# A change to a kernel

A Trainium2 kernel in Tile for eight cores. Each change is traced through the code before it is run; then its result is given, and at the end why.

## The inputs

From the reference program:

~~~python
kernel_name = 'mk_recurrent_d2_jaxref_r4_f5de78'
~~~

The reference program's inputs, by name, type and shape, before any split over the cores:

~~~text
L0_attn_x: bfloat16 [8, 512, 256]
L0_attn_w_qkv: bfloat16 [768, 256]
L0_attn_w_swiglu: bfloat16 [512, 256]
L0_attn_w_out: bfloat16 [256, 256]
L0_ffn_router_w1: bfloat16 [256, 128]
L0_ffn_router_w2: bfloat16 [128, 16]
L0_ffn_w1: bfloat16 [16, 256, 512]
L0_ffn_w2: bfloat16 [16, 256, 512]
L0_ffn_w3: bfloat16 [16, 512, 256]
L1_attn_ln_scale: bfloat16 [256]
L1_attn_ln_bias: bfloat16 [256]
L1_attn_wq: bfloat16 [256, 256]
L1_attn_wk: bfloat16 [256, 256]
L1_attn_wv: bfloat16 [256, 256]
L1_ffn_Wr: bfloat16 [256, 8]
L1_ffn_rb: bfloat16 [8]
L1_ffn_W1: bfloat16 [8, 256, 512]
L1_ffn_W2: bfloat16 [8, 512, 256]
L1_ffn_W3: bfloat16 [8, 256, 512]
L1_ffn_Ws1: bfloat16 [256, 512]
L1_ffn_Ws2: bfloat16 [512, 256]
L1_ffn_Ws3: bfloat16 [256, 512]
~~~

## The kernel

This version passes the check below. Parts that the changes do not touch are left out, as marked.

~~~python
import contextlib
import concourse.bass as bass
import concourse.tile as tile
from concourse import mybir
from concourse.libnrt import PhysicalAddress, logical_to_physical_core_id
from concourse.masks import make_identity
from concourse.replica_groups import get_dma_mask_from_physical
BF = mybir.dt.bfloat16
F32 = mybir.dt.float32
I32 = mybir.dt.int32
A = mybir.AluOpType
AF = mybir.ActivationFunctionType
AX = mybir.AxisListType
P = 128
# ... lines 15 to 25 left out
def kernel(tc, ins, outs):
    nc = tc.nc
    V, S, T, G, SP = nc.vector, nc.scalar, nc.tensor, nc.gpsimd, nc.sync
    out = outs[0]
    ins = {k: v[:] for k, v in ins.items()}
    with tc.sbuf_pool(name="const", bufs=1) as cp, tc.sbuf_pool(name="work", bufs=1) as wp, tc.sbuf_pool(name="we", bufs=8) as wep:
# ... lines 32 to 52 left out
        def load_pair(s1_, s2_, s3_):
            ts = []
            for nm, s_, pat in (("w1s", s1_, 0), ("w2s", s2_, 0), ("w3s", s3_, 1)):
                n = s_.shape[0]
                t_ = wep.tile([P, 2, 1024], BF, name=nm, tag=nm)
                if pat == 0:
                    v_ = t_[:, 0:n].rearrange("p e (k f) -> p e k f", k=2)
                else:
                    v_ = t_[:, 0:n].rearrange("p e (k f) -> p e k f", k=4)
                SP.dma_start(out=v_, in_=s_.rearrange("e (k p) f -> p e k f", p=P))
                ts.append(v_)
            return ts
        for q in range(8):
            e = slice(2 * q, 2 * q + 2)
            ew.append(load_pair(ins["L0_ffn_w1"][e], ins["L0_ffn_w2"][e], ins["L0_ffn_w3"][e]))
# ... lines 68 to 77 left out
        G.tensor_copy(lnTf[:], lnT[:])
# ... lines 79 to 88 left out
        ident = cp.tile([P, P], BF, name="ident")
        make_identity(nc, ident[:])
# ... lines 91 to 93 left out
        G.affine_select(
# ... lines 95 to 97 left out
        G.iota(iota1[:, 0, :], pattern=[[1, 64]], base=1, channel_multiplier=0, allow_small_or_imprecise_dtypes=True)
# ... lines 99 to 104 left out
        V.tensor_reduce(hmask[:], ident[:].rearrange("p (h d) -> p h d", d=16), AX.X, A.add)
        emask = cp.tile([P, 2], F32, name="emask")
        V.tensor_reduce(emask[:], hmask[:].rearrange("p (j t) -> p t j", t=2), AX.X, A.add)
        rev7 = cp.tile([1, 8], F32, name="rev7")
        G.iota(rev7[:], pattern=[[-1, 8]], base=7, channel_multiplier=0, allow_small_or_imprecise_dtypes=True)
# ... lines 110 to 112 left out
        def rsq(o, i):
            G.tensor_tensor(out=o, in0=i, in1=mhalf[:, 0 : i.shape[-1]], op=A.pow)
# ... lines 115 to 123 left out
        ) as rp:
# ... lines 125 to 127 left out
            with tc.manual_schedule(engines={mybir.EngineType.Activation, mybir.EngineType.PE}):
# ... lines 129 to 131 left out
                V.tensor_scalar(vv[:, 0:4], mv[:, :, 1], 1e-5, None, A.add)
                V.tensor_scalar(vv[:, 4:8], mv[:, :, 1], 1.0 + EPS, EPS * 1e-5, A.mult, A.add)
# ... lines 134 to 144 left out
                for k in range(2):
                    t = PS([P, 6, 128], BF)
                    for j in range(6):
                        T.transpose(t[:, j], wq_r[:, j, k * 128 : k * 128 + 128], ident[:])
                    S.copy(wqT[:, k], t[:].rearrange("p j c -> p (j c)"))
                xnT = W([P, 2, 512], BF, "xnT")
                t = PS([P, 2, 4, 128], BF)
                for i in range(4):
                    for k in range(2):
                        T.transpose(t[:, k, i], xn[:, i, k * 128 : k * 128 + 128], ident[:])
                V.tensor_copy(xnT[:].rearrange("p k c -> p (k c)"), t[:].rearrange("p k i c -> p (k i c)"))
                t = PS([P, 2, 4, 128], BF)
                for k in range(2):
                    for j in range(4):
                        T.transpose(t[:, k, j], wsg_r[:, j, k * 128 : k * 128 + 128], ident[:])
# ... lines 160 to 167 left out
                V.scalar_tensor_tensor(hs[:], hth[:], 1.0, hp[:], A.add, A.mult)
                lg = PS([64, 256])
                def logits():
                    t = PS([P, 2, 2, 128], BF)
                    for k in range(2):
                        for j in range(2):
                            T.transpose(t[:, k, j], wo_r[:, j, k * 128 : k * 128 + 128], ident[:])
# ... lines 175 to 188 left out
                G.tensor_scalar(ncc[:, :, 0], cc[:], -1.0, None, A.mult)
                G.tensor_copy(ncc[:, :, 1], cc[:])
                G.tensor_tensor(c2[:], ncc[:], ncc[:], A.mult)
                G.tensor_scalar(c2[:], c2[:], 1.0 / 256, None, A.mult)
                junk = W([P, 256], BF, "junk")
                qks = []
                for ii in range(2):
                    vps = PS([P, 2, 256])
                    s2 = slice(2 * ii, 2 * ii + 2)
                    for h in range(2):
                        i = 2 * ii + h
                        qk = PS([P, 2, 256])
                        qks.append(qk)
# ... lines 202 to 221 left out
                    for h in range(2):
                        i = 2 * ii + h
                        S.activation(vs[:, i], vps[:, h], AF.Copy, scale=cc[:, i : i + 1])
                    G.tensor_tensor(ssq[:, s2], ssq[:, s2], c2[:, s2], A.mult)
                    S.activation(lsq[:, s2], ssq[:, s2], AF.Ln, bias=cst[:, 1:2])
                    S.activation(rqk[:, s2], lsq[:, s2], AF.Exp, scale=-0.5)
                    G.tensor_tensor(rqk[:, s2], rqk[:, s2], ncc[:, s2], A.mult)
                cs = []
                for i in range(4):
                    S.activation(wkv[:, i, 0:256], qks[i][:, 1], AF.Exp, scale=rqk[:, i, 1:2])
                    G.tensor_tensor(wkv[:, i, 256:512], vs[:, i], wkv[:, i, 0:256], A.mult)
                    S.activation(eq[:, i], qks[i][:, 0], AF.Exp, scale=rqk[:, i, 0:1])
                def cumsum(i):
                    c = PS([P, 2, 256])
                    cs.append(c)
# ... lines 237 to 269 left out
                def denom(i):
                    den = rp.tile([P, 256], F32, name="den", tag="den", bufs=4)
                    S.activation(den[:], cs[i][:, 0], AF.Ln, bias=cst[:, 0:1])
                    kvs = rp.tile([P, 256], BF, name="kvs", tag="kvs", bufs=4)
                    S.copy(kvs[:], cs[i][:, 1])
                    G.tensor_tensor(den[:], den[:], lnq[:, i], A.add)
                    dens.append((den, kvs))
                def gated(i):
                    den, kvs = dens[i]
                    y1 = rp.tile([P, 256], BF, name="y1", tag="y1")
                    S.activation(y1[:], den[:], AF.Exp, scale=-1.0)
                    G.tensor_tensor(yy[:, i], kvs[:], y1[:], A.mult)
# ... lines 282 to 286 left out
                for j in range(2):
                    T.transpose(tmp_[:, j], mk[:, j * 128 : j * 128 + 128], ident[0:64, 0:64])
# ... lines 289 to 323 left out
                V.scalar_tensor_tensor(sm[:, 3:4], zz[:, 0:1], 1e-9, zz[:, 1:2], A.mult, A.add)
                V.tensor_copy(sm[0:32, 4:5], sm[32:64, 3:4])
                V.tensor_tensor(sm[0:32, 5:6], sm[0:32, 3:4], sm[0:32, 4:5], A.add)
# ... lines 327 to 332 left out
                def GA(hf):
                    for k in range(2):
# ... lines 335 to 345 left out
                        else:
                            S.copy(xeT[:, k, hf * 512 : hf * 512 + 512], g[:])
                ST = W([P, 8, 4, 128], BF, "ST")
                def STH(hf):
                    ts = [PS([P, 2, 4, 128], BF) for _ in range(2)]
                    for i in range(4):
                        for q in range(4):
                            T.transpose(
                                ts[q // 2][:, q % 2, i],
                                Sel[:, i, 8 * hf + 2 * q : 8 * hf + 2 * q + 2].rearrange("p e j -> p (e j)"),
                                ident[:],
# ... lines 357 to 376 left out
                def GU(q):
# ... lines 378 to 380 left out
                    for dst, ws in ((g, w1s), (u, w2s)):
                        for eo in range(2):
                            e = 2 * q + eo
                            for fb in range(4):
                                for k in range(2):
                                    T.matmul(
                                        dst[:, eo, fb],
# ... lines 388 to 392 left out
                    sg = rp.tile([P, 2, 4, 64], BF, name="sg0", tag="sg0")
                    S.activation(sg[:], g[:], AF.Silu)
                    hh = rp.tile([P, 2, 4, 64], BF, name="hh0", tag="hh0")
# ... lines 396 to 423 left out
                for j in range(2):
                    T.transpose(tmp2[:, j], wg[:, j * 128 : j * 128 + 128], ident[0:64, 0:64])
# ... lines 426 to 432 left out
                for i in range(4):
                    for k in range(2):
                        T.transpose(t[:, k, i], yy[:, i, k * 128 : k * 128 + 128], ident[:])
                S.copy(yT[:].rearrange("p k c -> p (k c)"), t[:].rearrange("p k i c -> p (k i c)"))
# ... lines 437 to 439 left out
                for fb in range(2):
# ... lines 441 to 446 left out
                    th = rp.tile([P, 512], BF, name="th5", tag="th5")
                    S.activation(th[:], g[:], AF.Silu)
                    V.tensor_tensor(zT[:, fb], th[:], u[:], A.mult)
                cmb = [PS([P, 2, 256]) for _ in range(2)]
# ... lines 451 to 459 left out
                for ii in range(2):
                    o = PS([P, 2, 256])
                    for h in range(2):
                        i = 2 * ii + h
                        for k in range(2):
                            T.matmul(o[:, h], zT[:, k, i * 128 : i * 128 + 128], woT[:, k], start=k == 0, stop=k == 1)
                    V.tensor_tensor(s0[:, 2 * ii : 2 * ii + 2], o[:], xn[:, 2 * ii : 2 * ii + 2], A.add)
# ... lines 467 to 474 left out
                x1 = wp.tile([P, 4, 256], F32, name="x1")
                sx = wp.tile([P, 4], F32, name="sx")
                sq = wp.tile([P, 4], F32, name="sq")
                for ii in range(2):
                    th = rp.tile([P, 2, 256], BF, name="th6", tag="th6")
                    S.activation(th[:], cmb[ii][:], AF.Silu)
                    b = rp.tile([P, 2, 256], BF, name="b6", tag="b6")
                    V.tensor_tensor(b[:], th[:], s0[:, 2 * ii : 2 * ii + 2], A.mult)
                    for h in range(2):
                        i = 2 * ii + h
                        V.scalar_tensor_tensor(
                            x1[:, i], b[:, h], 1.0, xt[:, i], A.mult, A.add, accum_out=sx[:, i : i + 1]
                        )
                S.preload_act_table_set("natural_log_exp_and_others")
                for i in range(3):
                    S.activation(junk[:], x1[:, i], AF.Square, accum_out=sq[:, i : i + 1])
                junk3 = W([P, 256], BF, "junk3")
                V.scalar_tensor_tensor(
                    junk3[:], x1[:, 3], 1.0, x1[:, 3], A.mult, A.mult, accum_out=sq[:, 3:4]
# ... lines 494 to 496 left out
        ) as rp, contextlib.ExitStack() as es:
            cur_pool[0] = wp1
            every = [wep.tile([P, 2, 1024], BF, name=nm, tag=nm) for nm in ("w1s", "w2s") * 2]
            again = [wep.tile([P, 2, 1024], BF, name="w3s", tag="w3s") for _ in range(4)]
            alert = W([P, 8], I32, "alert")
            G.memset(alert[:], 0)
# ... lines 503 to 511 left out
            xn2 = W([P, 4, 256], BF, "xn2")
# ... lines 513 to 515 left out
            va = W([P, 4, 16, 32], BF, "va")
            qm = W([P, 2, 2, 512], BF, "qm")
# ... lines 518 to 520 left out
            att = W([P, 4, 256], BF, "att")
            flgi = W([1, 32], I32, "flgi")
            G.memset(va[:], 1.0)
            with tc.psum_pool(name="psc", bufs=2) as pc, tc.psum_pool(name="psf", bufs=4) as pf:
                def PF(shape, dt=F32):
                    return pf.tile(shape, dt, name="pf", tag="pf")
                def expert(wts, chunks, fac, silu=False, late=0):
                    hT = rp.tile([P, 4, 512], BF, name="hT1", tag="hT1")
                    gs = {}
                    def gate(fb):
                        g = PF([P, 512])
                        for k in range(2):
                            T.matmul(g[:], wts[1][:, k, fb * 128 : fb * 128 + 128], x1T[:, k], start=k == 0, stop=k == 1)
                        th = rp.tile([P, 512], BF, name="th7", tag="th5")
                        if silu:
                            S.activation(th[:], g[:], AF.Silu)
                            a = th
                        else:
                            S.activation(th[:], g[:], AF.Tanh, scale=0.5)
                            if fb < late:
                                a = (th, g)
                            else:
                                a = rp.tile([P, 512], BF, name="a7", tag="a5")
                                V.scalar_tensor_tensor(a[:], th[:], 1.0, g[:], A.add, A.mult)
                        gs[fb] = a
                    def up(fb):
                        u = PF([P, 512])
                        for k in range(2):
                            T.matmul(u[:], wts[0][:, k, fb * 128 : fb * 128 + 128], x1T[:, k], start=k == 0, stop=k == 1)
                        if isinstance(gs[fb], tuple):
                            th, g = gs[fb]
                            gu = rp.tile([P, 512], BF, name="gu", tag="a5")
                            V.tensor_tensor(gu[:], g[:], u[:], A.mult)
                            G.scalar_tensor_tensor(hT[:, fb], th[:], 1.0, gu[:], A.add, A.mult)
                        else:
                            V.tensor_tensor(hT[:, fb], gs[fb][:], u[:], A.mult)
                    def down(i):
                        y = PF([P, 256])
# ... lines 559 to 562 left out
                        else:
                            V.scalar_tensor_tensor(yacc[:, i], y[:], fac(i), yacc[:, i], A.mult, A.add)
                    for fb in range(4):
                        chunks.append((0.53, lambda fb=fb: gate(fb)))
                        chunks.append((0.53, lambda fb=fb: up(fb)))
                    for i in range(4):
                        chunks.append((0.53, lambda i=i: down(i)))
                def max_attention():
                    with tc.For_i(0, 16, 1) as hh:
                        qh = rp.tile([16, 2, 512], BF, name="qh", tag="qh", bufs=1)
                        for a in range(2):
                            ps = PF([16, 512])
# ... lines 575 to 578 left out
                            V.tensor_copy(qh[:, a], ps[:])
                        for i in range(4):
                            ps = PF([P, 512])
                            T.matmul(ps[:], qh[:, 0, i * 128 : i * 128 + 128], qh[:, 1], start=True, stop=True)
                            nm = rp.tile([P, 4], F32, name="nm", tag="nm", bufs=1)
                            V.tensor_reduce(nm[:, 0:1], ps[:], AX.X, A.max)
                            V.tensor_scalar(nm[:, 1:2], nm[:, 0:1], -1.0 / 16, None, A.mult)
                            pr = rp.tile([P, 512], BF, name="pr", tag="pr", bufs=1)
# ... lines 587 to 590 left out
                            t = PF([P, 4, 128], BF)
                            for kt in range(4):
                                T.transpose(t[:, kt], pr[:, kt * 128 : kt * 128 + 128], ident[:])
                            pt = rp.tile([P, 4, 128], BF, name="pt", tag="pt", bufs=1)
                            V.tensor_copy(pt[:], t[:])
                            o = PF([P, 16])
                            for kt in range(4):
                                T.matmul(
                                    o[:],
                                    pt[:, kt],
                                    va[:, kt, bass.ds(hh, 1), 0:16].rearrange("p h d -> p (h d)"),
                                    start=kt == 0,
                                    stop=kt == 3,
                                )
                            V.tensor_scalar(att[:, i, bass.ds(hh * 16, 16)], o[:], nm[:, 3:4], None, A.mult)
# ... lines 606 to 612 left out
                V.tensor_scalar(vv1[:, 0:4], var1[:], 1e-5, None, A.add)
                V.tensor_scalar(vv1[:, 4:8], var1[:], 1.0 + 1e-6, 1e-11, A.mult, A.add)
                rr1 = W([P, 8], F32, "rr1")
                lr1 = W([P, 8], F32, "lr1")
                with tc.manual_schedule(engines={mybir.EngineType.Activation, mybir.EngineType.PE}):
# ... lines 618 to 621 left out
                    for i in range(4):
                        if i < 3:
                            V.tensor_scalar(
                                zn[:, i], x1[:, i], mean1[:, i : i + 1], rr1[:, 4 + i : 5 + i], A.subtract, A.mult
                            )
                        else:
                            S.activation(
                                zn[:, i], x1[:, i], AF.Identity, bias=nb[:, i : i + 1], scale=rr1[:, 4 + i : 5 + i]
                            )
                    for h in range(2):
                        tz = [PF([P, 2, 128], BF) for _ in range(2)]
                        for a in range(2):
                            for k in range(2):
                                T.transpose(tz[k][:, a], zn[:, 2 * h + a, k * 128 : k * 128 + 128], ident[:])
                        V.tensor_scalar(
# ... lines 637 to 641 left out
                            A.add,
# ... lines 643 to 651 left out
                    V.tensor_scalar(xn1[:, 3], x1[:, 3], mean1[:, 3:4], rr1[:, 3:4], A.subtract, A.mult)
                    def proj(g):
                        if g:
                            pk, pq = PF([P, 512]), PF([P, 512])
                            for ps, a in ((pk, 1), (pq, 0)):
                                for k in range(2):
                                    T.matmul(
                                        ps[:], wqk[:, a, k, g * 128 : g * 128 + 128], x2T[:, k], start=k == 0, stop=k == 1
                                    )
                            V.tensor_copy(kT[:, g], pk[:])
                            for a in range(2):
                                V.tensor_scalar(qm[:, g, a], pq[:], emask[:, a : a + 1], None, A.mult)
                            return
                        hs_ = [slice(0, 256), slice(256, 512)]
                        pks, pqs = [], []
                        for h in hs_:
                            pqs.append(PF([P, 256]))
                            pks.append(PF([P, 256]))
                            for ps, a in ((pqs[-1], 0), (pks[-1], 1)):
                                for k in range(2):
                                    T.matmul(ps[:], wqk[:, a, k, 0:128], x2T[:, k, h], start=k == 0, stop=k == 1)
                            V.tensor_scalar(qm[:, 0, 0, h], pqs[-1][:], emask[:, 0:1], None, A.mult)
                            if h.start == 0:
                                V.tensor_copy(kT[:, 0, h], pks[0][:])
                        V.tensor_copy(kT[:, 0, hs_[1]], pks[1][:])
                        for h, pq in zip(hs_, pqs):
                            V.tensor_scalar(qm[:, 0, 1, h], pq[:], emask[:, 1:2], None, A.mult)
                    proj(0)
# ... lines 680 to 695 stand in the diff
                            )
                        for a in range(2):
                            S.activation(pts[g, kt][:, 2 * a : 2 * a + 2], sc[a][:], AF.Exp, scale=1.0 / 16)
                    def pv(g):
                        oT = PF([P, 2, 256])
                        for par in range(2):
                            for kt in range(4):
# ... lines 703 to 718 stand in the diff
                            lambda: V.reciprocal(rd[:], t[:, :, :, 16:17]),
                            lambda: V.tensor_tensor(
                                att[:, q, cl].rearrange("p (h a d) -> p a h d", a=2, d=16),
                                t[:, :, :, 0:16],
# ... lines 723 to 729 stand in the diff
                        V.tensor_copy(os_[:], oT[:])
                        t = PF([P, 2, 2, 4, 32], BF)
                        for i in range(2):
                            for par in range(2):
                                T.transpose(
                                    t[:, i, par].rearrange("p h d -> p (h d)"),
                                    os_[:, par, i * 128 : i * 128 + 128],
# ... lines 737 to 791 stand in the diff
                                stages[0][n]()
                            if n:
                                stages[1][n - 1]()
                    def final_all():
                        fixed = W([P, 4, 256], BF, "fixed")
                        for ii in range(2):
                            sl = slice(2 * ii, 2 * ii + 2)
                            th = rp.tile([P, 2, 256], BF, name="th8", tag="th6")
                            S.activation(th[:], yacc[:, sl], AF.Silu, scale=2.0)
                            V.tensor_tensor(s1[:, sl], att[:, sl], xn2[:, sl], A.add)
                            b = rp.tile([P, 2, 256], BF, name="b8", tag="b6")
                            V.tensor_tensor(b[:], th[:], s1[:, sl], A.mult)
                            V.tensor_tensor(fixed[:, sl], b[:], x1[:, sl], A.add)
                        return fixed
                    LIMIT = 8 * 64 + 7
                    pieces = [(0, 256), (256, 128), (384, 128), (0, 512)]
                    def sem(r, p):
                        return cc_.sems[12 + r - 1 if p == 3 else 4 * p + r // 2]
                    def slot(r, p):
                        if p == 3:
                            return again[r // 2][:, r % 2]
                        t0, n = pieces[p]
                        return every[r // 2][:, r % 2, 2 * t0 : 2 * t0 + 2 * n]
                    def store(eng, r, p, ap):
                        t0, n = pieces[p]
                        eng.dma_start(
# ... lines 818 to 826 left out
                    def send(arm, r, p, src, dst=None):
                        phys = lambda k: logical_to_physical_core_id(arm.logical - r + k, arm.node_id_4)
                        pa = PhysicalAddress.from_phys(phys(0), node_id=arm.node_id_4)
                        cc_.remote_dma(
                            slot(r, p) if dst is None else dst,
# ... lines 832 to 847 left out
                    def send_first():
                        cc_.wait_entry_barrier(synchronizes=[e[:] for e in every + again] + [alert[:]])
                        half0 = mines[0][:, 0:2].rearrange("p i d -> p (i d)")
# ... lines 851 to 868 left out
                    steps = [(g, kt) for g in range(4) for kt in range(4)]
                    step(*steps[0])
                    def vproj(ii):
                        ps = PF([P, 2, 16, 16])
                        for h in range(2):
                            i = 2 * ii + h
# ... lines 875 to 882 left out
                        V.tensor_copy(va[:, 2 * ii : 2 * ii + 2, :, 0:16], ps[:])
                    tx = [PF([P, 4, 128], BF) for _ in range(2)]
                    for i in range(4):
                        for k in range(2):
                            T.transpose(tx[k][:, i], xn1[:, i, k * 128 : k * 128 + 128], ident[:])
# ... lines 888 to 891 left out
                    lp = PF([P, 4, 8])
# ... lines 893 to 898 left out
                    V.tensor_tensor(sel[:], raw[:], rbb[:].unsqueeze(1).to_broadcast([P, 4, 8]), A.add)
# ... lines 900 to 907 left out
                    def extremes():
                        tt = lambda o, a, b, op: G.tensor_tensor(o, a, b, op)
                        for a in range(2):
# ... lines 911 to 913 left out
                            else:
                                tt(y[:], qm[:, :, 0], qm[:, :, 1], A.add)
                                tt(x[:], y[:], y[:], A.mult)
                            for n in (256, 128):
                                tt(y[:, :, 0:n], x[:, :, 0:n], x[:, :, n : 2 * n], A.add)
                                tt(x[:, :, 0:n], y[:, :, 0:n], y[:, :, 0:n], A.mult)
                            tt(x[:, :, 0:64], x[:, :, 0:64], x[:, :, 64:128], A.add)
                            tt(fin[:, 2 * a : 2 * a + 2], x[:, :, 0:32], x[:, :, 32:64], A.add)
                        for n in (16, 8, 4, 2, 1):
                            tt(fin[:, :, 0:n], fin[:, :, 0:n], fin[:, :, n : 2 * n], A.add)
                        tt(pw[:], fin[:, :, 0], mhalf[:, 12:16], A.pow)
                        tt(pw[:, 2:4], pw[:, 0:2], pw[:, 2:4], A.mult)
                    def guard():
                        qkm = pw[:, 2:4]
                        bnd = PF([1, 2, 8])
# ... lines 929 to 933 left out
                        V.tensor_scalar(bm[:, 1:2], bm[:, 0:1], 1.0, None, A.add)
# ... lines 935 to 943 left out
                    G.memset(warn[:], 0)
# ... lines 945 to 949 left out
                    SlT = W([P, 4, 128], BF, "SlT")
# ... lines 951 to 960 left out
                    def slots():
# ... lines 962 to 969 left out
                        G.tensor_tensor(Slw[:], Sl[:], wsel[:, :, 2:4].unsqueeze(3).to_broadcast([P, 4, 2, 64]), A.mult)
                    def gather():
                        g = PF([P, 2, 128])
# ... lines 973 to 982 left out
                    def slot_weights():
                        t = PF([P, 4, 128], BF)
                        for i in range(4):
                            T.transpose(t[:, i], Slw[:, i].rearrange("p a c -> p (a c)"), ident[:])
                        V.tensor_copy(SlT[:], t[:])
                    C = {}
                    def cup(which):
                        u = PF([P, 4, 2, 64])
                        for a in range(2):
                            for fb in range(4):
                                for k in range(2):
                                    T.matmul(
                                        u[:, fb, a],
                                        rk[2 + a][which][:, k, fb * 128 : fb * 128 + 128],
                                        xg[:, k, 64 * a : 64 * a + 64],
                                        start=k == 0,
                                        stop=k == 1,
                                    )
                        if which:
                            th = rp.tile([P, 4, 2, 64], BF, name="th7", tag="th5")
                            S.activation(th[:], u[:], AF.Tanh, scale=0.5)
                            C["a"] = rp.tile([P, 4, 2, 64], BF, name="a7", tag="a5")
                            V.scalar_tensor_tensor(C["a"][:], th[:], 1.0, u[:], A.add, A.mult)
                        else:
                            C["h"] = W([P, 4, 2, 64], BF, "ch")
                            V.tensor_tensor(C["h"][:], C["a"][:], u[:], A.mult)
                    def cdown():
                        y = PF([P, 256])
                        for fb in range(4):
                            for a in range(2):
                                T.matmul(
                                    y[64 * a : 64 * a + 64],
                                    C["h"][:, fb, a],
                                    rk[2 + a][2][:, fb],
                                    start=fb == 0,
                                    stop=fb == 3,
# ... lines 1019 to 1029 stand in the diff
                        ts = [wep.tile([P, 2, 1024], BF, name=nm, tag=nm) for nm in ("w1s", "w2s", "w3s")]
                        res = []
                        for a, e in enumerate(es_):
                            vs_ = []
                            for t_, s_, n in zip(ts, ("W1", "W3", "W2"), (2, 2, 4)):
                                v_ = t_[:, a].rearrange("p (k f) -> p k f", k=n)
                                eng.dma_start(
                                    out=v_,
                                    in_=ins["L1_ffn_" + s_][bass.ds(e, 1)].rearrange("e (k p) f -> p (e k) f", p=P),
                                )
                                vs_.append(v_)
                            res.append(vs_)
                        return res
                    def routing():
                        cnt = PF([1, 32])
                        posp = PF([P, 4, 8])
                        T.matmul(cnt[:], ones[:, 0:1], mk1[:].rearrange("p i e -> p (i e)"), start=True, stop=True)
                        for i in range(4):
                            for j in range(i + 1):
                                T.matmul(
                                    posp[:, i], (tri if j == i else ones)[:], mk1[:, j], start=j == 0, stop=j == i
                                )
                        V.tensor_tensor(pos1[:], posp[:], mk1[:], A.mult)
                        key = W([1, 8], F32, "key")
                        V.tensor_reduce(key[:], cnt[:].rearrange("p (i e) -> p e i", e=8), AX.X, A.add)
                        V.scalar_tensor_tensor(key[:], key[:], 8.0, rev7[:], A.mult, A.add)
                        key8 = W([1, 8], F32, "key8")
                        V.max(key8[:], key[:])
                        R["key8"] = key8
                        V.tensor_copy(flgi[:, 0:8], key8[:])
                        V.tensor_scalar(flgi[:, 8:16], flgi[:, 0:8], 7, 7, A.bitwise_and, A.bitwise_xor)
                        _, idx = nc.values_load_multi_w_load_instructions(
                            flgi[:, 8:16], engines=[mybir.EngineType.SP, mybir.EngineType.DVE], min_val=0, max_val=7, skip_runtime_bounds_check_because=WHY
                        )
                        rk.extend(load_experts(idx[0:2]) + load_experts(idx[2:4]))
                        R["idx"] = idx
                    def weights():
                        tt = W([P, 4, 8], F32, "tt")
                        V.tensor_scalar(tt[:], mk1[:], 1.0, 1e30, A.subtract, A.mult)
                        V.tensor_tensor(tt[:], tt[:], raw[:], A.add)
                        m1 = W([P, 4], F32, "m1")
                        V.tensor_reduce(m1[:], tt[:], AX.X, A.max)
                        V.tensor_tensor(tt[:], tt[:], m1[:].unsqueeze(2).to_broadcast([P, 4, 8]), A.subtract)
                        p8 = W([P, 4, 8], F32, "p8")
                        S.activation(p8[:], tt[:], AF.Exp)
                        sm1 = W([P, 4], F32, "sm1")
                        V.tensor_reduce(sm1[:], p8[:], AX.X, A.add)
                        V.reciprocal(sm1[:], sm1[:])
                        V.tensor_scalar(sm1[:], sm1[:], 0.5, None, A.mult)
                        V.tensor_tensor(w8[:], p8[:], sm1[:].unsqueeze(2).to_broadcast([P, 4, 8]), A.mult)
                        pick(range(4))
                        slots()
                    ex = [[], [], []]
                    expert([w_[:, 0] for w_ in sw], ex[0], None)
                    for r in range(2):
# ... lines 1085 to 1093 stand in the diff
                    total = sum(c for c, _ in fills) + 3 * 1.5 + 1.06
                    for i in range(4):
                        G.tensor_tensor(xn2[:, i], zn[:, i], lnb[:, 0], A.mult)
                        G.tensor_tensor(xn2[:, i], xn2[:, i], lnb[:, 1], A.add)
# ... lines 1098 to 1103 stand in the diff
                        step(*s_)
                        if n == 11:
# ... lines 1106 to 1116 stand in the diff
                        while done < len(fills) and (n == 15 or spent + fills[done][0] / 2 < total * (n - 1) / 12.5):
                            fills[done][1]()
                            spent += fills[done][0]
                            done += 1
                            if done == n_first:
# ... lines 1122 to 1127 stand in the diff
                        fl = []
                        expert(wts, fl, fac, silu=True)
                        for _, f in fl:
                            f()
                    def overflow(r):
                        ov = rp.tile([P, 4], F32, name="ov", tag="ov")
                        V.tensor_scalar(ov[:], pr[:, :, r - 2], 64.0, 2.0, A.is_gt, A.mult)
# ... lines 1135 to 1141 stand in the diff
                            with tc.If(keys[2] > LIMIT):
                                overflow(2)
                                with tc.If(keys[3] > LIMIT):
                                    overflow(3)
                            with tc.If(keys[4] > 7):
                                _, R["idx"] = nc.values_load_multi_w_load_instructions(
                                    flgi[:, 8:16],
                                    engines=[mybir.EngineType.Pool, mybir.EngineType.DVE],
                                    min_val=0,
                                    max_val=7,
                                    skip_runtime_bounds_check_because=WHY,
                                )
                                pick(range(4, 8))
                                for r in (4, 6):
                                    for a, wts in enumerate(load_experts(R["idx"][r : r + 2], G)):
                                        run_expert(wts, lambda i, r=r + a: wsel[:, i, r : r + 1])
                            with tc.If(flags[0] > 0):
                                max_attention()
                                S.preload_act_table_set("silu_and_others")
                            fixed = final_all()
            which = load(alert[0:1, :], [mybir.EngineType.Pool])
            bad = load(flgi[:, 17:18], [mybir.EngineType.Pool])
            whole = fixed[:].rearrange("p i d -> p (i d)")
            three = [mybir.EngineType.Pool, mybir.EngineType.SP, mybir.EngineType.Activation]
            for arm in tc.SwitchCoreId(three, n=512):
                r = arm.logical % 8
                if r:
                    for p in (1, 2):
                        send(arm, r, p, mines[0][:, 1 + p])
                    with tc.If(bad[0] > LIMIT):
                        send(arm, r, 3, whole)
                else:
                    for p in (1, 2):
# ... lines 1175 to 1179 left out
                        store(S, 0, p, mines[0][:, 1 + p])
                    with tc.If(bad[0] > LIMIT):
                        store(G, 0, 3, whole)
                    for s in range(1, 8):
                        with tc.If(which[s] > LIMIT):
                            receive(arm, [s], 3)
                            store(G, s, 3, slot(s, 3))
~~~

## The check

Each version is built for the chip and then run in the instruction-level simulator with its race detector on. The run must end, and the outputs must be finite and agree with the reference within bounds. A version can fail by a data race, a semaphore race, a deadlock, NaN or inf, wrong values, a read of memory that it has not written, or a refusal by the build. The simulator fills memory that was never written with NaN and refuses most reads of bytes that still belong to an earlier tile. Tile gives a tile its slot at its first write; tiles of one tag take their slots in the order in which the code first writes them, while other ready work may be reordered; a deadlock over slots is found when the kernel is built. The race detector takes semaphore waits and drains, with what follows from them, as order. Queue order serves between TensorE's matmuls and transposes, except in the row-tile case below; on another engine it does not order a compute instruction's write after an earlier compute instruction's read, whatever the distance. It also counts as data races, when nothing orders them, two engines on one PSUM bank and 32-partition quadrant, reads included; two matmuls from different row tiles of one tiling mode into one bank and quadrant; and two Pool instructions in which different Q7 cores both read or both write the same 16 partitions, the cores being counted from each operand's start partition. A wait on an engine's compute instruction covers its earlier compute instructions. Most reads of SBUF or PSUM bytes last written under another tensor's name are refused, padding included.

## Change 1, to the kernel above

~~~diff
--- before.py
+++ after.py
@@ -680,16 +680,20 @@
                     for i in range(3):
                         G.tensor_scalar(xn1[:, i], x1[:, i], mean1[:, i : i + 1], rr1[:, i : i + 1], A.subtract, A.mult)
                     pts = {}
-                    groups = [(0, 0), (0, 1), (1, 0), (1, 1)]
                     def step(g, kt):
-                        qh, hg = groups[g]
                         pts[g, kt] = rp.tile([P, 4, 2, 256], BF, name="pts", tag="pts", bufs=6)
                         sc = [pc.tile([P, 2, 2, 256], F32, name="sc", tag="sc") for _ in range(2)]
-                        for h in range(4):
+                        for j in range(4 if g < 2 else 8):
+                            h = j % 4
+                            if g < 2:
+                                hg, cols, dst = g, slice(0, 256), sc[h // 2][:, h % 2]
+                            else:
+                                hg, cols = j // 4, slice(128 * g, 128 * g + 128)
+                                dst = sc[h // 2][:, h % 2, hg].rearrange("p (a q) -> p a q", a=2)
                             T.matmul(
-                                sc[h // 2][:, h % 2],
+                                dst,
                                 kT[32 * h : 32 * h + 32, hg, kt * 128 : kt * 128 + 128],
-                                qm[32 * h : 32 * h + 32, hg, :, 256 * qh : 256 * qh + 256],
+                                qm[32 * h : 32 * h + 32, hg, :, cols],
                                 start=True,
                                 stop=True,
                                 tile_position=(32 * h, 0),
@@ -703,16 +707,34 @@
                                 for h in range(4):
                                     T.matmul(
                                         oT[32 * h : 32 * h + 32, par],
-                                        va[:, kt, 8 * groups[g][1] + 2 * h + par],
+                                        va[:, kt, 8 * g + 2 * h + par],
                                         pts[g, kt][:, h, par],
                                         start=kt == 0,
                                         stop=kt == 3,
                                         tile_position=(0, 32 * h),
                                     )
                         return oT
-                    def attend(g, i, t):
-                        qh, hg = groups[g]
-                        q = 2 * qh + i
+                    def pvq(g):
+                        last = g == 3
+                        if last:
+                            banks = [[PF([P, 128]) for _ in range(2)] for _ in range(2)]
+                            oT = [[t_[:] for t_ in b_] for b_ in banks]
+                        else:
+                            banks = [PF([P, 2, 128]) for _ in range(2)]
+                            oT = [[t_[:, par] for par in range(2)] for t_ in banks]
+                        for a, b, c in [(x, y, z) for x in range(4 if last else 2) for y in range(2) for z in range(2 if last else 4)]:
+                            kt, hg, par = (a, b, c) if last else (c, a, b)
+                            for h in range(4):
+                                T.matmul(
+                                    oT[hg][par][32 * h : 32 * h + 32],
+                                    va[:, kt, 8 * hg + 2 * h + par],
+                                    pts[g, kt][:, h, hg, 128 * par : 128 * par + 128],
+                                    start=kt == 0,
+                                    stop=kt == 3,
+                                    tile_position=(0, 32 * h),
+                                )
+                        return banks if not last else oT
+                    def attend(q, hg, t):
                         cl = slice(128 * hg, 128 * hg + 128)
                         rd = rp.tile([P, 2, 4, 1], F32, name="rd", tag="rd")
                         return [
@@ -723,7 +745,7 @@
                                 rd[:].to_broadcast([P, 2, 4, 16]),
                                 A.mult,
                             ),
-                            lambda: (G if g < 2 else V).tensor_tensor(s1[:, q, cl], att[:, q, cl], xn2[:, q, cl], A.add),
+                            lambda: (G if q < 2 else V).tensor_tensor(s1[:, q, cl], att[:, q, cl], xn2[:, q, cl], A.add),
                         ]
                     def pv2(g, oT):
                         os_ = rp.tile([P, 2, 256], BF, name="os", tag="os")
@@ -737,55 +759,53 @@
                                     ident[:],
                                 )
                         for i in range(2):
-                            for f in attend(g, i, t[:, i]):
+                            for f in attend(i, g, t[:, i]):
                                 f()
-                    def gate_half(ii):
-                        sl = slice(2 * ii, 2 * ii + 2)
-                        th = rp.tile([P, 2, 256], BF, name="th8", tag="th6")
+                    def unpack(hg, o):
+                        t = PF([P, 2, 4, 32], BF)
+                        for par in range(2):
+                            T.transpose(t[:, par].rearrange("p h d -> p (h d)"), o[:, par], ident[:])
+                        return t
+                    def pv2q(g, oT):
+                        os_ = [rp.tile([P, 2, 128], BF, name="osl", tag="osl") for _ in range(2)]
+                        for hg in range(2):
+                            V.tensor_copy(os_[hg][:], oT[hg][:])
+                            for f in attend(g, hg, unpack(hg, os_[hg])):
+                                f()
+                    def gate(sl):
+                        n = sl.stop - sl.start
+                        th = rp.tile([P, n, 256], BF, name="th8", tag="th6")
                         S.activation(th[:], yacc[:, sl], AF.Tanh)
-                        sb = rp.tile([P, 2, 256], BF, name="sb", tag="sb")
+                        sb = rp.tile([P, n, 256], BF, name="sb", tag="sb")
                         V.scalar_tensor_tensor(sb[:], th[:], 1.0, yacc[:, sl], A.add, A.mult)
                         return sb
                     mines = []
                     def first_half():
                         mines.append(W([P, 4, 256], BF, "xn1"))
-                        sb = gate_half(0)
+                        sb = gate(slice(0, 2))
                         b = rp.tile([P, 2, 256], BF, name="b8", tag="b6")
                         V.tensor_tensor(b[:], sb[:], s1[:, 0:2], A.mult)
                         G.tensor_tensor(mines[0][:, 0:2], b[:], x1[:, 0:2], A.add)
-                    def second_half():
-                        oT = [PF([P, 256]) for _ in range(2)]
-                        for kt in range(4):
-                            for par in range(2):
-                                for h in range(4):
-                                    T.matmul(
-                                        oT[par][32 * h : 32 * h + 32],
-                                        va[:, kt, 8 + 2 * h + par],
-                                        pts[3, kt][:, h, par],
-                                        start=kt == 0,
-                                        stop=kt == 3,
-                                        tile_position=(0, 32 * h),
-                                    )
-                        sb = gate_half(1)
-                        os_ = rp.tile([P, 2, 256], BF, name="os", tag="os")
+                    def third():
+                        sb = gate(slice(2, 3))
+                        b = rp.tile([P, 256], BF, name="b9", tag="b9")
+                        V.tensor_tensor(b[:], sb[:, 0], s1[:, 2], A.mult)
+                        V.tensor_tensor(mines[0][:, 2], b[:], x1[:, 2], A.add)
+                    def fourth():
+                        oT = pvq(3)
+                        sb = gate(slice(3, 4))
+                        os_ = [rp.tile([P, 2, 128], BF, name="osl", tag="osl") for _ in range(2)]
                         for par in range(2):
-                            S.copy(os_[:, par], oT[par][:])
-                        tl = []
-                        for i in range(2):
-                            t = PF([P, 2, 4, 32], BF)
-                            for par in range(2):
-                                T.transpose(
-                                    t[:, par].rearrange("p h d -> p (h d)"),
-                                    os_[:, par, i * 128 : i * 128 + 128],
-                                    ident[:],
-                                )
-                            tl.append(t)
-                        bs = [rp.tile([P, 256], BF, name="b9", tag="b9") for _ in range(2)]
-                        stages = [attend(3, i, tl[i]) for i in range(2)]
-                        for i in range(2):
-                            stages[i] += [
-                                lambda i=i: V.tensor_tensor(bs[i][:], sb[:, i], s1[:, 2 + i], A.mult),
-                                lambda i=i: V.tensor_tensor(mines[0][:, 2 + i], bs[i][:], x1[:, 2 + i], A.add),
+                            S.copy(os_[0][:, par], oT[0][par])
+                            V.tensor_copy(os_[1][:, par], oT[1][par])
+                        tl = [unpack(hg, os_[hg]) for hg in range(2)]
+                        b = rp.tile([P, 2, 128], BF, name="b9", tag="b9")
+                        stages = [attend(3, hg, tl[hg]) for hg in range(2)]
+                        for hg in range(2):
+                            cl = slice(128 * hg, 128 * hg + 128)
+                            stages[hg] += [
+                                lambda hg=hg, cl=cl: V.tensor_tensor(b[:, hg], sb[:, 0, cl], s1[:, 3, cl], A.mult),
+                                lambda hg=hg, cl=cl: V.tensor_tensor(mines[0][:, 3, cl], b[:, hg], x1[:, 3, cl], A.add),
                             ]
                         for n in range(6):
                             if n < 5:
@@ -1019,11 +1039,11 @@
                                 )
                         C["y"] = W([P, 256], BF, "cy")
                         V.tensor_copy(C["y"][:], y[:])
-                    def scatter(ii):
-                        o = PF([P, 2, 256])
-                        for h in range(2):
-                            T.matmul(o[:, h], SlT[:, 2 * ii + h], C["y"][:], start=True, stop=True)
-                        sl = slice(2 * ii, 2 * ii + 2)
+                    def scatter(sl):
+                        n = sl.stop - sl.start
+                        o = PF([P, n, 256])
+                        for h in range(n):
+                            T.matmul(o[:, h], SlT[:, sl.start + h], C["y"][:], start=True, stop=True)
                         V.tensor_tensor(yacc[:, sl], o[:], yacc[:, sl], A.add)
                     R = {}
                     def load_experts(es_, eng=SP):
@@ -1085,9 +1105,11 @@
                         expert(LazyWts(rk, r), ex[r + 1], lambda i, r=r: wsel[:, i, r : r + 1])
                     fills = ex[0][:8] + ex[1][:2] + ex[0][8:] + ex[1][2:8]
                     fills += [(0.55, gather)] + ex[2][:4] + [(0.53, lambda: cup(1)), (0.53, lambda: cup(0))]
-                    fills += ex[2][4:8] + ex[1][8:10] + [(0.3, slot_weights), (0.6, cdown)] + ex[2][8:10] + [(0.27, lambda: scatter(0))]
+                    fills += ex[2][4:8] + ex[1][8:10] + [(0.3, slot_weights), (0.6, cdown)] + ex[2][8:10] + [(0.27, lambda: scatter(slice(0, 2)))]
                     n_first = len(fills) + 2
-                    fills += ex[1][10:] + ex[2][10:] + [(0.27, lambda: scatter(1))]
+                    fills += ex[1][10:11] + ex[2][10:11] + [(0.15, lambda: scatter(slice(2, 3)))]
+                    n_third = len(fills) + 2
+                    fills += ex[1][11:] + ex[2][11:] + [(0.15, lambda: scatter(slice(3, 4)))]
                     fills.insert(1, (0.2, routing))
                     fills.insert(5, (0.1, weights))
                     osd = {}
@@ -1098,6 +1120,7 @@
                     spent, done = 0.0, 0
                     s1 = W([P, 4, 256], BF, "zn")
                     vproj(1)
+                    at14 = len(fills) + 1
                     for n, s_ in enumerate(steps):
                         if n < 2:
                             continue
@@ -1106,11 +1129,13 @@
                             guard()
                         g, kt = s_
                         if g > 0 and kt == 1:
-                            osd[g - 1] = pv(g - 1)
+                            osd[g - 1] = pv(g - 1) if g < 3 else pvq(g - 1)
                             spent += 1.2
                         if g > 0 and kt == 2:
-                            pv2(g - 1, osd[g - 1])
+                            (pv2 if g < 3 else pv2q)(g - 1, osd[g - 1])
                             spent += 0.3
+                            if n == 14:
+                                at14 = done + 1
                         if n == 2:
                             proj(1)
                             spent += 1.06
@@ -1122,6 +1147,8 @@
                                 flags = load(flgi[:, 16:18])
                                 first_half()
                                 send_first()
+                            if done == max(n_third, at14):
+                                third()
                         if n == 4:
                             extremes()
                     def run_expert(wts, fac):
@@ -1135,7 +1162,7 @@
                         V.tensor_tensor(wsel[:, :, r], wsel[:, :, r], ov[:], A.mult)
                         run_expert(rk[r], lambda i: wsel[:, i, r : r + 1])
                     with tc.manual_schedule(engines={mybir.EngineType.Activation, mybir.EngineType.PE, mybir.EngineType.DVE}):
-                        second_half()
+                        fourth()
                         with tc.If(flags[1] > LIMIT):
                             keys = load(flgi[:, 0:8])
                             S.preload_act_table_set("silu_and_others")
~~~

### Trace

1. The diff, hunk by hunk.
- `step`: `groups` goes. g<2 keeps one matmul per h. g=2,3 issue eight matmuls into halves of the `sc` banks, with query columns `128*g`.
- `pv`: the head index becomes `8 * g`.
- `pvq`: new. It takes two `pf` tiles for g=2 and four for g=3.
- `attend(q, hg, t)`: the arguments change, and the G/V choice now depends on q.
- `pv2`, `unpack`, `pv2q`: a new tag `osl`, with [P,2,128] bf16 tiles.
- `gate(sl)`, `third`, `fourth` replace `gate_half` and `second_half`. They use tags `th6`, `sb`, `b9`.
- `scatter(sl)`: the `pf` tile is [P,n,256].
- Fill list: `n_third` and `at14` are new, the scatter is split in three, and `third()` is called inside the loop.

2. Scores, banks. An `sc` tile is [P,2,2,256] F32, 4 KiB, so `sc[h // 2][:, h % 2]` is exactly one 2 KiB bank. For g=2: j=0 gives h=0, hg=0, columns 0..255 of bank 0 of `sc[0]`; j=3 gives h=3 in bank 1 of `sc[1]`; j=4 gives h=0, hg=1, columns 256..511 of bank 0 again; j=7 ends likewise with h=3. Do two row tiles meet in one bank? No. Bank and h correspond one to one, and j and j+4 share row tile 32h.
The second `start=True` clears the bank's written bits. By the Trainium skill's PSUM page it clears bits and not data, and the hg=0 half was one complete matmul, so nothing further accumulates there.

3. Scores, shapes. `qm` is [P,2,2,512], so `qm[32h:, hg, :, cols]` is [32,2,128] for g≥2. `dst` is [P,256] split as a=2, q=128, which matches. g=2 covers columns 256..383 and g=3 covers 384..511. `kT[:,1]` and `qm[:,1]` come from `proj(1)` at n=2, after step (0,2). Their first use is step (1,0) at n=4. The exp copies `sc[a]` into `pts[:, 2a:2a+2]`, so `pts` holds (h, hg, par·128+q), which is how `pvq` reads it.

4. `pts` slots, bufs=6. When `pvq(2)` is emitted at n=13, live tiles are (2,0..3), (3,0), (3,1): six. Step (3,2) takes its slot after `pvq(2)` has read (2,0). At the end (3,0..3) wait for `fourth`. No seventh is needed.

5. `pvq(2)`. The comprehension gives a=hg, b=par, c=kt. Within bank hg, par=0 runs kt 0..3 over four column tiles, then par=1 starts. Could the par=1 start break an open group? The par=0 group in every quadrant has already ended, so only finished bits are cleared. `tile_position=(0, 32 * h)` has one row position, with outputs on separate quadrants. Stationary `va[:, kt, 8*hg+2h+par]` is [128,32], filling 32 partitions. It closes.

6. `pvq(3)`. Here a=kt, b=hg, c=par, so four groups are open together. Each has its own `PF([P, 128])`, and PSUM tiles are padded to one bank, so no start clears another's bits. It takes all four `pf` slots. Can that lock up? Every earlier `pf` tile has its readers earlier in the code. Next, `unpack(0)` needs a slot: `S.copy(os_[0][:, par], oT[0][par])` frees two; those copies read only what the matmuls wrote, and the Tanh ahead of them on ACT waits on earlier work. `unpack(1)` needs `os_[1]`, whose DVE copies free the other two. There is no cycle.

7. `pf` during the loop. From n=13 to n=14 two banks are held instead of one, leaving two. The fills there are down chunks and scatter, each taking one tile and reading it at once. `late=0` holds no gate in PSUM. `pv2q` adds one `t` at a time. Slots come from a free pool, so held tiles do not block a rotation.

8. `osl` and the transposes. rp's default bufs is left out. With a single slot, `os_[1]` would wait for the transposes of `os_[0]`. In `pv2q` those precede it. In `fourth` the DVE copy would wait on PE, while PE's `unpack(0)` waits only on ACT. Any count works.
`unpack` writes a [P,2,4,32] bf16 tile, each par a full 128×128 transpose at unit step. `attend` reads `[..., 16:17]`, the row sums, and 0:16. The `att` view of 128 columns is h=4, a=2, d=16, so all operands are [P,2,4,16] and only one comes from PSUM.

9. Which engine adds `s1`? For g=0,1, `attend(i, g, ...)` has q=i<2, so G stays. q=2,3 use V. `att` and `xn2` are SBUF, legal for both.

10. Fill counts. Before the inserts: 8+2+4+6=20, then 1+4+2=27, then 4+2+2+2+1=38, so `n_first`=40. Three more make 41, so `n_third`=43. Three more make 44, and 46 with the inserts. `at14` begins at 47. Could `third()` never be called, or be called too early?
The costs: 36·0.53=19.08, plus 0.55+1.06+0.3+0.6+0.57+0.3, is 22.46. `total` is 28.02.
At n=11 the limit less other work is 22.42−4.06=18.36, short of `n_first`, whose fills sum to 20.04.
At n=12 it is 24.66−4.06=20.60. Fill 40 passes (19.905) and fill 41 passes (20.305), so `first_half` runs at n=12, after `pv2(1)` at n=10 filled `s1[:,0:2]`.
At n=13 it is 26.90−5.26=21.64. Fills 42, 43 and 44 pass (21.515 for 44), and 45 fails (22.045). At done=43 the test is max(43,47)=47, so no call.
At n=14 `pv2q(2)` runs, `at14`=45, and the remaining fills run. At done=45 `third()` is called, once.

11. What `third` reads. `yacc[:,2]` is complete: `ex[0]`'s downs are early, `ex[1][10]` and `ex[2][10]` are down(2), and `scatter(slice(2, 3))` is fill 43. `s1[:,2]` was written in both column halves by `pv2q(2)`. `mines[0]` exists from n=12. Its write of row 2 is disjoint from rows 0..1, which `send_first` sends. Part of `send_first` is left out.

12. ACT order in `third`. Tanh sits before the exp of step 15. It waits on DVE's scatter add, which depends on earlier work only. It closes without a cycle.

13. `fourth`. `down(3)` and `scatter(slice(3, 4))` are fills 44..46, all emitted by n=14. `stages[hg]` has 3+2=5 entries, and the loop to 6 covers both. `b[:, hg]`, `sb[:, 0, cl]`, `s1[:, 3, cl]` are [P,128]. The defaults `hg=hg, cl=cl` bind per trip. Both halves of `mines[0][:,3]` are written before the send of row 3.

14. `final_all` still reads `att`, `yacc` and `xn2` over all rows. All are written, and tags `th6`/`b6` keep their size. The `osl` growth is 512 bytes per buffer. The SBUF total cannot be formed from the printed lines.

15. Weighing. No fault was found. The riskiest access is `third` reading `s1[:,2]`, and `at14 = done + 1` set after `pv2q` closes it. The next is the shared `sc` bank, closed by `h = j % 4`, which keeps one row tile per bank. The forecast is a pass, with the unprinted pool sizes as the remaining risk.

Verdict before the run: it passes the check (chance of passing: 88 in 100).

### Result

The version passed the check.

## Why change 1 passed

A near version read memory that it had not written, or went out of bounds:

~~~text
concourse.bass_interp.WorkerFailure: Worker process crashed during simulation: 1 (exit code 1), 3 (exit code 1), 4 (exit code 1), 6 (exit code 1), 7 (exit code 1)
Worker 1 raised RuntimeError: Attempt to read data for sbuf tensor zn_1268 (id: 187) accessed memory that's potentially conflicting with
- zn_1110 (line 34, id: 149)
(The other workers' errors are in this exception's `raised`, and on stderr.)
~~~

From that version to this one (the hunks that bear on the fault; 2 others are left out):

~~~diff
--- before.py
+++ after.py
@@ -1115,4 +1121,5 @@
                     s1 = W([P, 4, 256], BF, "zn")
                     vproj(1)
+                    at14 = len(fills) + 1
                     for n, s_ in enumerate(steps):
                         if n < 2:
@@ -1128,4 +1135,6 @@
                             (pv2 if g < 3 else pv2q)(g - 1, osd[g - 1])
                             spent += 0.3
+                            if n == 14:
+                                at14 = done + 1
                         if n == 2:
                             proj(1)
@@ -1139,5 +1148,5 @@
                                 first_half()
                                 send_first()
-                            if done == n_third:
+                            if done == max(n_third, at14):
                                 third()
                         if n == 4:
~~~

The easiest place to break is the moment when `third()` is emitted. It reads `s1[:, 2]`, and `pv2q(2)` first writes that row at n=14. By the fill costs, fills 42 to 44 go out at n=13, so `done` reaches `n_third` = 43 one step too early. The near version called `third()` on `if done == n_third:`, so its multiply was written before that row's `s1` writes.

`s1 = W([P, 4, 256], BF, "zn")` reuses the name of the earlier `zn`. The message names exactly this pair: a read of `zn_1268` on bytes conflicting with `zn_1110`. That the failing read is `V.tensor_tensor(b[:], sb[:, 0], s1[:, 2], A.mult)` is likely; the message does not print the instruction.

In the passing version, `at14 = len(fills) + 1` holds the call back at n=13, since max(43, 47) = 47. At n=14 `at14 = done + 1` gives 45 after `pv2q` has been emitted, so the next fill triggers `third()` once. The deciding rule, from the check and the message, is that most reads of bytes last written under another tile's name are refused.

The near version's other two differing hunks are not printed; the diff's heading counts them as not bearing on this fault. No run tests them separately.

On a chip. No chip run of this version is shown, and a pass in the simulator leaves that open.

The trace in hindsight. The forecast was right. Step 10 decided it, and step 11 tied the call to the writer of `s1[:,2]`. Recounted: 46 fills sum to 22.46 and `total` is 28.02. At n=13 the fill limit is 26.90−5.26=21.64, so `done` goes from 41 to 44. At n=14 `at14` is 45, and one call follows. 

Step 8 left rp's default buffer count open, step 11 part of `send_first`, and step 14 the SBUF total. The pass settles for this build that it fits and finds no slot deadlock. It also finds no refused read or race in the simulated run.

To carry over. When a consumer is emitted by a running fill count and its producer at a fixed loop step, compute the step at which the count is reached and check that the producer is emitted earlier.
